# A change to a kernel

A Trainium2 kernel in raw Bass. Each change is traced through the code before it is run; then its result is given, and at the end why.

## The inputs

From the reference program:

~~~python
kernel_name = 'mk_vit_tower_postln_d1_tok_img1024_r4_32d1c8'
~~~

The reference program's inputs, by name, type and shape:

~~~text
x: float32 [16, 3, 96, 96]
L0_tok_ln1_w: float32 [768]
L0_tok_W: float32 [256, 768]
L0_tok_ln2_w: float32 [256]
L0_attn_Wq: float32 [2048, 256]
L0_attn_Wk: float32 [2048, 256]
L0_attn_Wv: float32 [2048, 256]
L0_attn_Wo: float32 [256, 2048]
L0_attn_lambda_q1: float32 [8, 128]
L0_attn_lambda_k1: float32 [8, 128]
L0_attn_lambda_q2: float32 [8, 128]
L0_attn_lambda_k2: float32 [8, 128]
L0_attn_rms_scale: float32 [256]
L0_ffn_Wg: float32 [256, 8]
L0_ffn_W1: float32 [8, 256, 352]
L0_ffn_W2: float32 [8, 256, 352]
L0_ffn_W3: float32 [8, 352, 256]
L0_ffn_Ws1: float32 [256, 704]
L0_ffn_Ws2: float32 [256, 704]
L0_ffn_Ws3: float32 [704, 256]
~~~

## The kernel

This version passes the check below. Parts that the changes do not touch are left out, as marked.

~~~python
from contextlib import ExitStack
import concourse.bass as bass
from concourse import mybir
F32 = mybir.dt.float32
F32R = mybir.dt.float32r
U32 = mybir.dt.uint32
ACT = mybir.ActivationFunctionType
ALU = mybir.AluOpType
AX_X = mybir.AxisListType.X
P = 128
IMAGES = 16
IMG_TOK = 36
TOK = IMAGES * IMG_TOK
TILES = 5
TROWS = [min(P, TOK - P * t) for t in range(TILES)]
D = 256
DC = D // P
PATCH = 768
KC = PATCH // P
HEADS = 8
# ... lines 21 to 27 stand in the diff
SHARED0 = 64
CHUNKS = 28
SHARED_CHUNKS = 6
EPS = 1e-5
LAMBDA_INIT = 0.8 - 0.6 * 0.7408182206817179
SCALE = 1.0 / 128 ** 0.5
OUT_C = 1.0 - LAMBDA_INIT
def build(nc, x, tokw, consts, pe_tab, g2, wqk, wv, wo, ident_d, masks, wg, s12, s3, w12, w3, out):
    ctx = ExitStack()
    with ctx:
        def sb(name, shape, dt=F32):
            return ctx.enter_context(nc.sbuf_tensor(name, shape, dt))
        def sem(name):
            return ctx.enter_context(nc.semaphore(name))
        region = sb("region", [P, TILES * PATCH])
        xr = region[:, :].rearrange("p (t f) -> p t f", t=TILES)
        xg_raw = region[0:GRP, 0:2 * GRPS * D].rearrange("p (g d) -> p g d", d=D)
        gates = region[:, 0:4 * TOK].rearrange("p (s n) -> p s n", s=4)
        split_region = sb("split_region", [P, 2 * KC * TOK], F32R)
        xT = [split_region[:, i * KC * TOK:(i + 1) * KC * TOK].rearrange("p (k n) -> p k n", k=KC) for i in range(2)]
        h2T = [split_region[:, i * DC * TOK:(i + 1) * DC * TOK].rearrange("p (k n) -> p k n", k=DC) for i in range(2)]
        base12 = 2 * DC * TOK
# ... lines 50 to 59 left out
        ident = sb("ident", [P, P])
        ones = sb("ones", [P, P])
        pet = sb("pet", [P, TILES, D])
        g2b = sb("g2b", [P, D])
        mask_raw = sb("mask_raw", [2, GRP + HALF])
        mask = sb("mask", [2, GRP + HALF], F32R)
# ... lines 66 to 71 left out
        hT = [sb(f"hT{i}", [P, DC, TOK], F32R) for i in range(2)]
# ... lines 73 to 76 left out
        qk_raw = sb("qk_raw", [P, 2, 4 * D])
        v_raw = sb("v_raw", [P, 2, 2 * D])
        o_raw = sb("o_raw", [P, 2, 2 * D])
        qks = [sb(f"qks{i}", [P, 2, 4 * D], F32R) for i in range(2)]
        vs = [sb(f"vs{i}", [P, 2, 2 * D], F32R) for i in range(2)]
        os_ = [sb(f"os{i}", [P, 2, 2 * D], F32R) for i in range(2)]
        qkT = [sb(f"qkT{i}", [P, 4, HALF], F32R) for i in range(2)]
        prob = sb("prob", [GRP, 2 * GRPS, GRP])
        smax = sb("smax", [GRP, 2 * GRPS])
        ssum = sb("ssum", [GRP, 2 * GRPS])
        rsum = sb("rsum", [GRP, 2 * GRPS])
        attn = sb("attn", [GRP, GRPS, GRP])
        aT = [sb(f"aT{i}", [GRP, HALF], F32R) for i in range(2)]
        axT = [sb(f"axT{i}", [P, DC, HALF], F32R) for i in range(2)]
        oT = [sb(f"oT{i}", [P, 2, DC, TOK], F32R) for i in range(2)]
        sq = sb("sq", [P, DC, HALF])
        sqs = sb("sqs", [P, 2, TOK])
        ms = sb("ms", [P, TILES])
        rinv = sb("rinv", [P, TILES])
        wgr = sb("wgr", [P, DC, EXPERTS])
        wgs = [sb(f"wgs{i}", [P, DC, EXPERTS], F32R) for i in range(2)]
        logit = sb("logit", [P, TILES, EXPERTS])
        top = sb("top", [P, TILES, 8])
        topi = sb("topi", [P, TILES, 8], U32)
        topf = sb("topf", [P, TILES, 2])
        iota = sb("iota", [P, EXPERTS])
# ... lines 103 to 108 stand in the diff
        sil = ffn_rows[:, 0:TOK].rearrange("p (s n) -> p s n", s=2)
        hraw = ffn_rows[:, TOK:2 * TOK].rearrange("p (s n) -> p s n", s=2)
        hh = [a[:, :, :].rearrange("p k d -> p (k d)")[:, 0:TOK].rearrange("p (s n) -> p s n", s=2) for a in tws]
        yT = tw[:, :, :].rearrange("p k d -> p (k d)")[:, 0:DC * TOK].rearrange("p (k n) -> p k n", k=DC)
        ax = tw[:, :, :].rearrange("p k d -> p (k d)")[0:GRP, 0:GRPS * D].rearrange("p (g d) -> p g d", g=GRPS)
        ps = ctx.enter_context(nc.psum_tensor("ps", [P, 8, 512], F32))
        h_dram = nc.dram_tensor("h_scratch", (TOK, D), F32, kind="Internal").ap()
        g_dram = nc.dram_tensor("gate_scratch", (EXPERTS * 11, TOK), F32, kind="Internal").ap()
        ld_const = sem("ld_const")
        ld_mask = sem("ld_mask")
        ld_tw = sem("ld_tw")
        h_stored = sem("h_stored")
        ld_xg = sem("ld_xg")
        g_stored = sem("g_stored")
        out_stored = sem("out_stored")
        mem_ready = sem("mem_ready")
        stat1 = sem("stat1")
        rstd1 = sem("rstd1")
        rstd2 = sem("rstd2")
        rstd3 = sem("rstd3")
# ... lines 129 to 138 left out
        stat2 = sem("stat2")
# ... lines 140 to 175 left out
        pe_o = sem("pe_o")
        act_hi = sem("act_hi")
        act_o = sem("act_o")
        dve_o = sem("dve_o")
        pool_sq = sem("pool_sq")
        pe_stat = sem("pe_stat")
        dve_stat = sem("dve_stat")
        pool_rinv = sem("pool_rinv")
        pe_f = sem("pe_f")
        dve_f = sem("dve_f")
        hi_qk = sem("hi_qk")
        lo_qk = sem("lo_qk")
        hi_v = sem("hi_v")
        lo_v = sem("lo_v")
        hi_o = sem("hi_o")
        lo_o = sem("lo_o")
        stat3 = sem("stat3")
        h2_ready = sem("h2_ready")
        pe_h2t = sem("pe_h2t")
# ... lines 195 to 200 stand in the diff
        pe_gt = sem("pe_gt")
        gt_ready = sem("gt_ready")
        hi_12 = sem("hi_12")
        lo_12 = sem("lo_12")
        hi_3 = sem("hi_3")
        lo_3 = sem("lo_3")
        pe_up = sem("pe_up")
        act_sil = sem("act_sil")
        pool_gate = sem("pool_gate")
        dve_h = sem("dve_h")
        act_h = sem("act_h")
        dve_hl = sem("dve_hl")
        pe_dn = sem("pe_dn")
        y_ready = sem("y_ready")
        pe_yt = sem("pe_yt")
        y_tok = sem("y_tok")
        stat4 = sem("stat4")
        y_done = sem("y_done")
        iota_ready = sem("iota_ready")
        ld_x = [sem(f"ld_x{t}") for t in range(TILES)]
        ld_qk = [sem(f"ld_qk{i}") for i in range(2)]
# ... lines 222 to 227 left out
        def tcols(t):
            return slice(P * t, P * t + TROWS[t])
# ... lines 230 to 232 left out
        def _(sp):
            for t in range(TILES):
                sp.dma_start(xr[0:TROWS[t], t, :], x[P * t:P * t + TROWS[t], :]).then_inc(ld_x[t], 16)
                if t == 0:
                    sp.dma_start(ident[:], ident_d).then_inc(ld_ident, 16)
                    sp.dma_start(cst[:], consts).then_inc(ld_tw, 16)
                    sp.dma_start(tw[:], tokw).then_inc(ld_tw, 16)
            sp.dma_start(qk_raw[:, 0, :], wqk[0, :, :]).then_inc(ld_qk[0], 16)
            sp.dma_start(g2b[:], g2.broadcast_to([P, D])).then_inc(ld_const, 16)
            sp.dma_start(pet[:, 0:4, :], pe_tab[0:512, :].rearrange("(t p) d -> p t d", p=P)).then_inc(ld_const, 16)
            sp.dma_start(pet[0:64, 4, :], pe_tab[512:TOK, :]).then_inc(ld_const, 16)
            sp.dma_start(wgr[:], wg).then_inc(ld_const, 16)
            sp.dma_start(mask_raw[:], masks).then_inc(ld_mask, 16)
            sp.dma_start(qk_raw[:, 1, :], wqk[1, :, :]).then_inc(ld_qk[1], 16)
# ... lines 247 to 249 left out
            for t in range(TILES):
                sp.wait_ge(h_ready, t + 1)
                sp.dma_start(h_dram[P * t:P * t + TROWS[t], :], h[0:TROWS[t], t, :]).then_inc(h_stored, 16)
# ... lines 253 to 258 left out
            def head_pair(i):
                for r in range(2):
                    hd = 2 + 2 * i + r
                    sp.wait_ge(lo_qk, 2 * i + r + 1)
                    sp.dma_start(qk_raw[:, r, :], wqk[bass.ds(hd, 1), :, :].rearrange("a p n -> p (a n)")).then_inc(ld_qk[r], 16)
# ... lines 264 to 269 left out
            def load_gate(i, r):
                for b in range(4):
                    sp.dma_start(gates[32 * b:32 * b + 32, r, :],
                                 g_dram[bass.ds(4 * i + b, 1), :].broadcast_to([32, TOK])).then_inc(ld_g[r], 16)
# ... lines 274 to 281 left out
            sp.dma_start(g_dram.rearrange("(e k) n -> e k n", k=11),
                         gateT[:, :].unsqueeze(1).broadcast_to([EXPERTS, 11, TOK])).then_inc(g_stored, 16)
            load_w(5, 1)
            sp.wait_ge(g_stored, 16)
            for r in range(4):
                load_gate(r, r)
            for c in range(6, 10):
                load_w(c, c % 2)
            def gate_rest(c, r4):
                sp.wait_ge(pool_gate, 2 * (c - 4 - SHARED_CHUNKS) + 2)
                load_gate(c - SHARED_CHUNKS, r4)
                load_w(c, r4 % 2)
            with sp.Fori(0, 4) as i:
                for r in range(4):
                    gate_rest(10 + 4 * i + r, r)
            for r in range(2):
                gate_rest(26 + r, r)
            for t in range(TILES):
                sp.wait_ge(y_done, t + 1)
                sp.dma_start(out[P * t:P * t + TROWS[t], :], h[0:TROWS[t], t, :]).then_inc(out_stored, 16)
            sp.wait_ge(out_stored, 16 * TILES)
        def mm3(o, lhs, rhs, first, last):
            nc.tensor.matmul(o, lhs[0], rhs[0], start=first, stop=False)
            nc.tensor.matmul(o, lhs[0], rhs[1], start=False, stop=False)
# ... lines 306 to 314 stand in the diff
                pe.wait_ge(xn_ready, t + 1)
                if t >= 2:
                    pe.wait_ge(dve_t, 2 * (t - 1))
                for k in range(KC):
                    l = nc.tensor.transpose(ps[:, 2 * (t % 2) + k // 3, P * (k % 3):P * (k % 3) + n],
                                            xr[0:n, t, P * k:P * k + P], ident[0:n, 0:n])
                    if k % 3 == 2:
                        l.then_inc(pe_t, 1)
            def token_product(t):
                n = TROWS[t]
                pe.wait_ge(dve_t, 2 * (t + 1))
                if t == 0:
                    pe.wait_ge(tw_lo, KC)
                if t >= 3:
                    pe.wait_ge(h_part, t - 2)
                for k in range(KC):
                    l = mm3(ps[0:n, 4 + t % 3, 0:D], [a[:, k, tcols(t)] for a in xT], [a[:, k, :] for a in tws],
                            k == 0, k == KC - 1)
                l.then_inc(pe_z, 1)
            def h_transposes(t):
                n = TROWS[t]
                pe.wait_ge(h_ready, t + 1)
                if t >= 1:
                    pe.wait_ge(dve_ht, t)
                for k in range(DC):
                    l = nc.tensor.transpose(ps[:, 7, P * k:P * k + n], h[0:n, t, P * k:P * k + P], ident[0:n, 0:n])
                l.then_inc(pe_ht, 1)
            def lambda_sums():
                pe.wait_ge(mem_ready, 1)
                pe.wait_ge(lam_prod, 1)
# ... lines 345 to 350 stand in the diff
            token_product(1)
            patch_transposes(3)
            token_product(2)
            patch_transposes(4)
            pe.wait_ge(lam_exp, 1)
            h_transposes(0)
            token_product(3)
            h_transposes(1)
            token_product(4)
            h_transposes(2)
            def project(u, it, j):
                hd, hs, bank = u // 2, (u // 2) % 2, j
                if j == 0:
                    pe.wait_ge(lo_qk, hd + 1 + 2 * it)
                    if u <= 1:
                        pe.wait_ge(dve_ht, 3 if u == 0 else TILES)
                if u >= 3:
                    if j < 2:
                        pe.wait_ge(dve_ax, 2 * (u - 3) + j + 1 + 8 * it)
                    else:
                        pe.wait_ge(dve_o, 2 * (u - 3) + j - 1 + 8 * it)
                c0 = (j % 2) * 2 * D + (j // 2) * P
                cols = slice(HALF * (u % 2), HALF * (u % 2) + HALF)
                for k in range(DC):
                    l = mm3(ps[:, bank, 0:HALF], [a[:, hs, c0 + k * D:c0 + k * D + P] for a in qks],
                            [a[:, k, cols] for a in hT], k == 0, k == DC - 1)
                l.then_inc(pe_q, 1)
            def scores(u, it):
# ... lines 379 to 383 left out
                for j in range(2):
                    nc.tensor.matmul(ps[0:GRP, 4 + j, 0:HALF], mask[:, 0:GRP], mask[:, GRP:GRP + HALF], start=True, stop=False)
                    for g in range(GRPS):
                        c = slice(GRP * g, GRP * g + GRP)
                        l = mm3(ps[0:GRP, 4 + j, c], [a[:, 2 * j, c] for a in qkT], [a[:, 2 * j + 1, c] for a in qkT],
                                False, g == GRPS - 1)
                l.then_inc(pe_s, 1)
            def attn_transpose(s, it):
# ... lines 392 to 398 left out
                for g in range(GRPS):
                    l = nc.tensor.transpose(ps[0:GRP, 6, GRP * g:GRP * g + GRP], attn[:, g, :], ident[0:GRP, 0:GRP])
                l.then_inc(pe_pt, 1)
            def attend(u, it):
# ... lines 403 to 405 left out
                for b in range(2):
# ... lines 407 to 410 left out
                    for g in (2 * b, 2 * b + 1):
                        l = mm3(ps[0:GRP, b, D * (g % 2):D * (g % 2) + D], [a[:, GRP * g:GRP * g + GRP] for a in aT],
                                [a[:, GRPS * (u % 2) + g, :] for a in xg], True, True)
                    l.then_inc(pe_av, 1)
            def ax_transposes(u, it):
                pe.wait_ge(act_av, 2 * u + 2 + 8 * it)
                for k in range(DC):
                    for g in range(GRPS):
                        l = nc.tensor.transpose(ps[:, k, GRP * g:GRP * g + GRP], ax[:, g, P * k:P * k + P],
                                                ident[0:GRP, 0:GRP])
                    l.then_inc(pe_ax, 1)
            def values(u, it):
# ... lines 423 to 426 left out
                for e in range(DC):
# ... lines 428 to 431 left out
                    for k in range(DC):
                        l = mm3(ps[:, 2 + e, 0:HALF], [a[:, hs, k * D + P * e:k * D + P * e + P] for a in vs],
                                [a[:, k, :] for a in axT], k == 0, k == DC - 1)
                    l.then_inc(pe_o, 1)
            def sum_squares(hd, t, bank):
                return nc.tensor.matmul(ps[0:TROWS[t], bank, t:t + 1], sqs[:, hd % 2, tcols(t)], ones[:, 0:1],
# ... lines 438 to 445 left out
            def output_tile(hd, t, bank):
                for k in range(DC):
                    l = mm3(ps[0:TROWS[t], bank, 0:D], [a[:, hd % 2, k, tcols(t)] for a in oT],
                            [a[:, hd % 2, k * D:k * D + D] for a in os_], k == 0, k == DC - 1)
                l.then_inc(pe_f, 1)
            def output_tiles(hd, it, tiles):
                for t in tiles:
# ... lines 453 to 457 left out
                    elif t == 1:
                        pe.wait_ge(dve_stat, hd + 1 + 2 * it)
# ... lines 460 to 477 left out
                    square_sums((s - 3) // 2, it)
                if 1 <= s <= UNITS:
                    attend(s - 1, it)
                if s >= 3:
                    if s % 2 == 1:
                        output_tiles((s - 3) // 2, it, (0, 1, 2))
                    else:
                        output_tiles((s - 4) // 2, it, (3, 4))
                if 1 <= s <= UNITS:
                    ax_transposes(s - 1, it)
                if s + 1 < UNITS:
                    scores(s + 1, it)
                if 1 <= s <= UNITS:
                    values(s - 1, it)
            for s in range(0, 4):
                step(s)
            with pe.Fori(0, 2) as i:
                for r in range(4):
                    step(4 + r, i)
# ... lines 497 to 502 stand in the diff
            attend(14, 0)
            output_tiles(6, 0, (2, 3))
            ax_transposes(14, 0)
            output_tiles(6, 0, (4,))
# ... lines 507 to 512 stand in the diff
                l = sum_squares(7, t, 5)
            l.then_inc(pe_stat, 1)
            pe.wait_ge(lo_o, HEADS)
            pe.wait_ge(dve_o, 30)
# ... lines 517 to 522 stand in the diff
                pe.wait_ge(h2_ready, t + 1)
                for k in range(DC):
# ... lines 525 to 530 stand in the diff
            pe.wait_ge(dve_stat, HEADS)
            for t in range(2, TILES):
                l = sum_squares(7, t, 5)
            l.then_inc(pe_stat, 1)
            pe.wait_ge(dve_o, 2 * UNITS)
            pe.wait_ge(dve_f, 36)
            output_tile(7, 2, 6)
# ... lines 538 to 543 stand in the diff
                c, cs, m = v // 2, (v // 2) % 2, up_rows(v // 2)
                cols = slice(HALF * (v % 2), HALF * (v % 2) + HALF)
                if v <= 1:
                    pe.wait_ge(dve_h2t, 3 + 2 * v)
                if v % 2 == 0:
                    pe.wait_ge(lo_12, c + 1 + 2 * it)
                if v >= 2:
                    pe.wait_ge(act_sil, v - 1 + 4 * it)
                for i in range(2):
                    if v >= 2 and i == 1:
                        pe.wait_ge(dve_h, v - 1 + 4 * it)
                    for k in range(DC):
                        l = mm3(ps[0:m, 2 * (v % 2) + i, 0:HALF], [a[:, cs, i, k, 0:m] for a in w12s],
                                [a[:, k, cols] for a in h2T], k == 0, k == DC - 1)
                    l.then_inc(pe_up, 1)
            def down(v, it=0):
                c, cs, m = v // 2, (v // 2) % 2, up_rows(v // 2)
                if v % 2 == 0:
                    pe.wait_ge(lo_3, c + 1 + 2 * it)
                pe.wait_ge(dve_hl, v + 1 + 4 * it)
                for k in range(DC):
                    l = mm3(ps[:, 4 + 2 * (v % 2) + k, 0:HALF], [a[0:m, cs, P * k:P * k + P] for a in w3s],
                            [a[0:m, v % 2, :] for a in hh], c == 0, c == CHUNKS - 1)
                l.then_inc(pe_dn, 1)
# ... lines 568 to 579 stand in the diff
            down(1)
# ... lines 581 to 587 stand in the diff
            for t in range(TILES):
# ... lines 589 to 594 stand in the diff
                    up(6 + r, i)
                    down(4 + r, i)
            for v in range(52, 56):
                if v + 2 < 2 * CHUNKS:
                    up(v + 2)
                down(v)
            for t in range(TILES):
                n = TROWS[t]
                pe.wait_ge(y_ready, 4)
                if t >= 4:
                    pe.wait_ge(y_tok, t - 3)
                for k in range(DC):
                    l = nc.tensor.transpose(ps[0:n, t % 4, P * k:P * k + P], yT[:, k, tcols(t)], ident[:, :])
                l.then_inc(pe_yt, 1)
        @block.scalar
        def _(act):
            def copy(o, i, scale=1.0):
                return nc.scalar.activation(o, i, ACT.Copy, scale=scale)
            def patch_apply(t):
                n = TROWS[t]
                act.wait_ge(nmr_ready, t + 1)
                nc.scalar.activation(xr[0:n, t, :], xr[0:n, t, :], ACT.Identity, bias=nmr[0:n, t:t + 1],
                                     scale=rstd[0:n, t:t + 1]).then_inc(xn_ready, 1)
            def patches_hi(t):
                n = TROWS[t]
                for b in range(2):
                    act.wait_ge(pe_t, 2 * t + b + 1)
                    copy(xT[0][:, 3 * b:3 * b + 3, tcols(t)],
                         ps[:, 2 * (t % 2) + b, 0:384].rearrange("p (k n) -> p k n", k=3)[:, :, 0:n]).then_inc(act_t, 1)
            def h_hi(t):
                n = TROWS[t]
                act.wait_ge(pe_ht, t + 1)
                copy(hT[0][:, :, tcols(t)],
                     ps[:, 7, 0:D].rearrange("p (k n) -> p k n", k=DC)[:, :, 0:n]).then_inc(act_ht, 1)
            patch_apply(0)
            act.wait_ge(ld_tw, 32)
            for k in range(KC):
                copy(tws[0][:, k, :], tw[:, k, :], gam1[:, k:k + 1]).then_inc(tw_hi, 1)
            patches_hi(0)
            patch_apply(1)
            act.wait_ge(pe_lam, 1)
# ... lines 636 to 648 stand in the diff
            def proj_hi(u, it, j):
                act.wait_ge(pe_q, 4 * u + j + 1 + 16 * it)
                copy(qkT[0][:, j, :], ps[:, j, 0:HALF]).then_inc(act_q, 1)
            def step(s, it=0):
                if s + 1 < UNITS:
                    proj_hi(s + 1, it, 0)
                    proj_hi(s + 1, it, 1)
                if 1 <= s <= UNITS:
                    act.wait_ge(pe_pt, s + 4 * it)
                    copy(aT[0][:], ps[0:GRP, 6, 0:HALF]).then_inc(act_pt, 1)
                if s + 1 < UNITS:
                    proj_hi(s + 1, it, 2)
                    proj_hi(s + 1, it, 3)
                if 0 <= s < UNITS:
                    act.wait_ge(dve_sub, s + 1 + 4 * it)
                    nc.scalar.activation(prob[:], prob[:], ACT.Exp, scale=SCALE).then_inc(act_exp, 1)
                if 1 <= s <= UNITS:
                    u = s - 1
                    for b in range(2):
# ... lines 668 to 670 left out
                        copy(ax[:, 2 * b:2 * b + 2, :], ps[0:GRP, b, 0:2 * D].rearrange("p (g d) -> p g d", g=2)).then_inc(act_av, 1)
                if s % 2 == 1 and (s + 3) // 2 < HEADS:
# ... lines 673 to 675 left out
                    act.wait_ge(ld_qk[hd % 2], 16 * (hd // 2 + 1 + it))
                    copy(qks[0][:, hd % 2, :], qk_raw[:, hd % 2, :]).then_inc(hi_qk, 1)
                if s % 2 == 0 and s < UNITS:
# ... lines 679 to 682 left out
                    copy(vs[0][:, hd % 2, :], v_raw[:, hd % 2, :]).then_inc(hi_v, 1)
                if 1 <= s <= UNITS:
                    for k in range(DC):
                        act.wait_ge(pe_ax, 2 * u + k + 1 + 8 * it)
                        copy(axT[0][:, k, :], ps[:, k, 0:HALF]).then_inc(act_ax, 1)
                    for e in range(DC):
                        act.wait_ge(pe_o, 2 * u + e + 1 + 8 * it)
                        copy(oT[0][:, (u // 2) % 2, e, HALF * (u % 2):HALF * (u % 2) + HALF], ps[:, 2 + e, 0:HALF],
# ... lines 691 to 693 left out
                        nc.scalar.activation(sq[:, e, :], ps[:, 2 + e, 0:HALF], ACT.Square).then_inc(act_o, 1)
                if s % 2 == 0 and s < UNITS:
# ... lines 696 to 698 left out
                    copy(os_[0][:, hd % 2, :], o_raw[:, hd % 2, :]).then_inc(hi_o, 1)
# ... lines 700 to 703 left out
            act.wait_ge(ld_qk[1], 16)
            copy(qks[0][:, 1, :], qk_raw[:, 1, :]).then_inc(hi_qk, 1)
            step(0)
            act.wait_ge(ld_xg, 16)
            for i in range(2):
                copy(xg[0][:, GRPS * i:GRPS * i + GRPS, :], xg_raw[:, GRPS * i:GRPS * i + GRPS, :]).then_inc(xg_hi, 1)
# ... lines 710 to 716 left out
            for t in range(TILES):
                n = TROWS[t]
                act.wait_ge(pe_h2t, t + 1)
                copy(h2T[0][:, :, tcols(t)],
                     ps[:, t, 0:D].rearrange("p (k n) -> p k n", k=DC)[:, :, 0:n]).then_inc(act_h2t, 1)
            def silu(v, it=0):
# ... lines 723 to 726 left out
                nc.scalar.activation(sil[0:m, v % 2, :], ps[0:m, 2 * (v % 2), 0:HALF], ACT.Silu).then_inc(act_sil, 1)
            def hidden_hi(v, it=0):
# ... lines 729 to 732 left out
                copy(hh[0][0:m, v % 2, :], hraw[0:m, v % 2, :]).then_inc(act_h, 1)
# ... lines 734 to 744 left out
            for k in range(DC):
                copy(yT[:, k, HALF:TOK], ps[:, 6 + k, 0:HALF]).then_inc(y_ready, 1)
        @block.vector
        def _(dve):
            V = nc.vector
            V.memset(mhalf[:], -0.5)
            V.memset(ones[:], 1.0)
# ... lines 752 to 759 left out
            def tok_weights_lo():
                for k in range(KC):
                    dve.wait_ge(tw_hi, k + 1)
                    V.scalar_tensor_tensor(tws[1][:, k, :], tw[:, k, :], gam1[:, k:k + 1], tws[0][:, k, :].bitcast(F32),
                                           ALU.mult, ALU.subtract).then_inc(tw_lo, 1)
            def patch_norm(t):
                n = TROWS[t]
# ... lines 767 to 772 left out
            def patches_lo(t):
                n = TROWS[t]
                for b in range(2):
                    dve.wait_ge(act_t, 2 * t + b + 1)
                    c = slice(3 * b, 3 * b + 3)
                    V.tensor_tensor(xT[1][:, c, tcols(t)],
                                    ps[:, 2 * (t % 2) + b, 0:384].rearrange("p (k n) -> p k n", k=3)[:, :, 0:n],
                                    xT[0][:, c, tcols(t)].bitcast(F32), ALU.subtract).then_inc(dve_t, 1)
            def token_stats(t):
                n = TROWS[t]
                dve.wait_ge(pe_z, t + 1)
                V.bn_stats(bns[0:n, t, 0, :], ps[0:n, 4 + t % 3, 0:D]).then_inc(stat2, 1)
                dve.wait_ge(stat2, 2 * t + 1)
                dve.wait_ge(xn_ready, t + 1)
                V.bn_aggr(mv[0:n, t, :], bns[0:n, t, 0, :]).then_inc(stat2, 1)
            def token_norm(t):
                n = TROWS[t]
                if t == 0:
                    dve.wait_ge(ld_const, 16 * 4)
                dve.wait_ge(stat2, 2 * t + 2)
                V.scalar_tensor_tensor(h[0:n, t, :], ps[0:n, 4 + t % 3, 0:D], mv[0:n, t, 0:1], g2b[0:n, :],
                                       ALU.subtract, ALU.mult).then_inc(h_part, 1)
                dve.wait_ge(h_part, t + 1)
                dve.wait_ge(rstd2, t + 1)
                V.scalar_tensor_tensor(h[0:n, t, :], h[0:n, t, :], rstd[0:n, t:t + 1], pet[0:n, t, :],
                                       ALU.mult, ALU.add).then_inc(h_ready, 1)
            def h_lo(t):
                n = TROWS[t]
                dve.wait_ge(act_ht, t + 1)
                V.tensor_tensor(hT[1][:, :, tcols(t)],
                                ps[:, 7, 0:D].rearrange("p (k n) -> p k n", k=DC)[:, :, 0:n],
                                hT[0][:, :, tcols(t)].bitcast(F32), ALU.subtract).then_inc(dve_ht, 1)
# ... lines 805 to 828 left out
            V.tensor_tensor(nlam[:], lexp[:, HEADS:2 * HEADS], lexp[:, 0:HEADS], ALU.subtract).then_inc(lam_part, 1)
# ... lines 830 to 833 left out
            s_view = ps[0:GRP, 4:6, 0:HALF].rearrange("p j (g n) -> p j g n", g=GRPS)
# ... lines 835 to 841 left out
            def subtract_max(u, it):
# ... lines 843 to 845 left out
                for j in range(2):
                    l = V.tensor_tensor(p_view[:, j, :, :], s_view[:, j, :, :],
                                        stats_view(smax)[:, j, :].unsqueeze(2).broadcast_to([GRP, GRPS, GRP]), ALU.subtract)
# ... lines 849 to 859 left out
            def proj_lo(u, it, j):
                dve.wait_ge(act_q, 4 * u + j + 1 + 16 * it)
                V.tensor_tensor(qkT[1][:, j, :], ps[:, j, 0:HALF], qkT[0][:, j, :].bitcast(F32),
                                ALU.subtract).then_inc(dve_q, 1)
            def add_tile(t, bank):
                n = TROWS[t]
                V.scalar_tensor_tensor(h[0:n, t, :], ps[0:n, bank, 0:D], rinv[0:n, t:t + 1], h[0:n, t, :],
# ... lines 867 to 875 left out
            def attn_lo(u, it):
                dve.wait_ge(act_pt, u + 1 + 4 * it)
                V.tensor_tensor(aT[1][:], ps[0:GRP, 6, 0:HALF], aT[0][:].bitcast(F32), ALU.subtract).then_inc(dve_pt, 1)
            def mean_squares(rows, cols, bank):
                c = 1.0 / (OUT_C * OUT_C)
                return V.tensor_scalar(ms[0:rows, cols], ps[0:rows, bank, cols], c / D, EPS * c, ALU.mult, ALU.add)
            def ax_lo(u, it):
                for k in range(DC):
                    dve.wait_ge(act_ax, 2 * u + k + 1 + 8 * it)
                    V.tensor_tensor(axT[1][:, k, :], ps[:, k, 0:HALF], axT[0][:, k, :].bitcast(F32),
                                    ALU.subtract).then_inc(dve_ax, 1)
            def o_lo(u, it):
                cols = slice(HALF * (u % 2), HALF * (u % 2) + HALF)
                for e in range(DC):
                    dve.wait_ge(act_o, 2 * u + e + 1 + 8 * it)
                    V.scalar_tensor_tensor(oT[1][:, (u // 2) % 2, e, cols], ps[:, 2 + e, 0:HALF], rms[:, e:e + 1],
                                           oT[0][:, (u // 2) % 2, e, cols].bitcast(F32),
                                           ALU.mult, ALU.subtract).then_inc(dve_o, 1)
            def step(s, it=0):
# ... lines 895 to 904 left out
                if s % 2 == 1 and s >= 3:
# ... lines 906 to 910 left out
                    mean_squares(64, slice(4, 5), 7).then_inc(dve_stat, 1)
# ... lines 912 to 941 left out
            V.tensor_copy(wgs[0][:], wgr[:]).then_inc(wg_split, 1)
            dve.wait_ge(wg_split, 1)
            V.tensor_tensor(wgs[1][:], wgr[:], wgs[0][:].bitcast(F32), ALU.subtract).then_inc(wg_split, 1)
            row_max(0, 0)
            step(0)
            def groups_lo(i):
                g = slice(GRPS * i, GRPS * i + GRPS)
                dve.wait_ge(xg_hi, i + 1)
                V.tensor_tensor(xg[1][:, g, :], xg_raw[:, g, :], xg[0][:, g, :].bitcast(F32), ALU.subtract).then_inc(xg_lo, 1)
# ... lines 951 to 970 left out
            def split3_lo(c, it=0):
                m = up_rows(c)
                dve.wait_ge(hi_3, c + 1 + 2 * it)
                V.tensor_tensor(w3s[1][0:m, c % 2, :], r3[0:m, c % 2, :], w3s[0][0:m, c % 2, :].bitcast(F32),
                                ALU.subtract).then_inc(lo_3, 1)
            def norm_stats(t, done):
                n = TROWS[t]
# ... lines 978 to 980 left out
            def normalise(t):
                n = TROWS[t]
                dve.wait_ge(rstd3, t + 1)
                V.tensor_scalar(h[0:n, t, :], h[0:n, t, :], mv[0:n, t, 0:1], rstd[0:n, t:t + 1],
                                ALU.subtract, ALU.mult).then_inc(h2_ready, 1)
            def h2_lo(t):
                n = TROWS[t]
                dve.wait_ge(act_h2t, t + 1)
                V.tensor_tensor(h2T[1][:, :, tcols(t)],
                                ps[:, t, 0:D].rearrange("p (k n) -> p k n", k=DC)[:, :, 0:n],
                                h2T[0][:, :, tcols(t)].bitcast(F32), ALU.subtract).then_inc(dve_h2t, 1)
# ... lines 992 to 1003 left out
            mean_squares(64, slice(4, 5), 7).then_inc(dve_stat, 1)
# ... lines 1005 to 1014 left out
            mean_squares(P, slice(0, 2), 5).then_inc(dve_stat, 1)
# ... lines 1016 to 1020 left out
            ax_lo(15, 0)
            for t in range(2):
                dve.wait_ge(dve_f, 36 + t)
                norm_stats(t, stat3)
            o_lo(15, 0)
            for t in range(2):
                normalise(t)
            dve.wait_ge(pe_stat, 9)
            mean_squares(P, slice(2, 4), 5)
            mean_squares(64, slice(4, 5), 5).then_inc(dve_stat, 1)
            for t in range(2):
                h2_lo(t)
            dve.wait_ge(pool_rinv, 9)
            for t in range(2, TILES):
                dve.wait_ge(pe_f, 36 + t)
                add_tile(t, (6, 7, 4)[t - 2])
                dve.wait_ge(dve_f, 36 + t)
                norm_stats(t, stat3)
            for t in range(2, TILES):
                normalise(t)
# ... lines 1041 to 1047 stand in the diff
                dve.wait_ge(dve_small, 1)
                for t in range(TILES):
                    l = V.max(top[:, t, :], logit[:, t, :])
                l.then_inc(dve_small, 1)
                dve.wait_ge(dve_small, 2)
                V.tensor_tensor(prb[:, :, 0:1], top[:, :, 1:2], top[:, :, 0:1], ALU.subtract).then_inc(dve_small, 1)
                for t in range(TILES):
                    l = V.max_index(topi[:, t, :], top[:, t, :], logit[:, t, :])
                l.then_inc(dve_small, 1)
                dve.wait_ge(dve_small, 4)
                V.tensor_copy(topf[:], topi[:, :, 0:2]).then_inc(dve_small, 1)
                dve.wait_ge(act_small, 1)
                V.tensor_scalar(prb[:, :, 2:3], prb[:, :, 1:2], 1.0, None, ALU.add).then_inc(dve_small, 1)
                dve.wait_ge(dve_small, 6)
                V.reciprocal(prb[:, :, 2:3], prb[:, :, 2:3]).then_inc(dve_small, 1)
                dve.wait_ge(dve_small, 7)
                V.tensor_tensor(prb[:, :, 3:4], prb[:, :, 1:2], prb[:, :, 2:3], ALU.mult).then_inc(dve_small, 1)
                dve.wait_ge(dve_small, 8)
                for t in range(TILES):
# ... lines 1067 to 1072 left out
            def hidden(v, it=0):
# ... lines 1074 to 1076 left out
                else:
                    dve.wait_ge(pool_gate, v - 2 * SHARED_CHUNKS + 1 + 4 * it)
                dve.wait_ge(pe_up, 2 * v + 2 + 8 * it)
                if v >= 2:
                    dve.wait_ge(act_h, v - 1 + 4 * it)
                    dve.wait_ge(dve_hl, v - 1 + 4 * it)
                V.tensor_tensor(hraw[0:m, v % 2, :], ps[0:m, 2 * (v % 2) + 1, 0:HALF], sil[0:m, v % 2, :],
                                ALU.mult).then_inc(dve_h, 1)
            def hidden_lo(v, it=0):
                m = up_rows(v // 2)
                dve.wait_ge(act_h, v + 1 + 4 * it)
                V.tensor_tensor(hh[1][0:m, v % 2, :], hraw[0:m, v % 2, :], hh[0][0:m, v % 2, :].bitcast(F32),
                                ALU.subtract).then_inc(dve_hl, 1)
            def ffn_step(v, it=0):
                if v % 2 == 1 and v // 2 + 2 < CHUNKS:
                    split12_hi(v // 2 + 2, it)
                hidden(v, it)
                if v % 2 == 1 and v // 2 + 1 < CHUNKS:
                    split3_hi(v // 2 + 1, it)
# ... lines 1096 to 1101 stand in the diff
            for v in range(2, 5):
                ffn_step(v)
            dve.wait_ge(pe_gt, 1)
            V.tensor_copy(gateT[:, 0:384], ps[0:EXPERTS, 0, 0:384])
            V.tensor_copy(gateT[:, 384:TOK], ps[0:EXPERTS, 1, 0:192]).then_inc(gt_ready, 1)
            for v in range(5, 2 * SHARED_CHUNKS):
                ffn_step(v)
            with dve.Fori(0, 10) as i:
                for r in range(4):
                    ffn_step(2 * SHARED_CHUNKS + r, i)
            for v in range(52, 56):
                ffn_step(v)
            dve.wait_ge(pe_dn, 2 * CHUNKS)
            for k in range(DC):
                V.tensor_copy(yT[:, k, 0:HALF], ps[:, 4 + k, 0:HALF]).then_inc(y_ready, 1)
            for t in range(TILES):
                n = TROWS[t]
                dve.wait_ge(pe_yt, t + 1)
                V.tensor_tensor(h[0:n, t, :], ps[0:n, t % 4, 0:D], h[0:n, t, :], ALU.add).then_inc(y_tok, 1)
                dve.wait_ge(y_tok, t + 1)
                norm_stats(t, stat4)
            for t in range(TILES):
                n = TROWS[t]
                dve.wait_ge(rstd4, t + 1)
                V.tensor_scalar(h[0:n, t, :], h[0:n, t, :], mv[0:n, t, 0:1], rstd[0:n, t:t + 1],
                                ALU.subtract, ALU.mult).then_inc(y_done, 1)
        @block.gpsimd
        def _(pool):
            G = nc.gpsimd
            steps = [0]
            def lo(o, i, hi, done):
                return G.tensor_tensor(o, i, hi.bitcast(F32), ALU.subtract).then_inc(done, 1)
            def inv_std(t, done, start, ready):
                pool.wait_ge(done, start + 2 * t + 2)
                n = TROWS[t]
                G.tensor_scalar(mv[0:n, t, 1:2], mv[0:n, t, 1:2], EPS, 1.0, ALU.add, ALU.mult).then_inc(eps_added, 1)
                steps[0] += 1
                pool.wait_ge(eps_added, steps[0])
                G.tensor_tensor(rstd[0:n, t:t + 1], mv[0:n, t, 1:2], mhalf[0:n, 0:1], ALU.pow).then_inc(ready, 1)
            G.iota(iota[:], pattern=[[1, EXPERTS]], base=0, channel_multiplier=0,
                   allow_small_or_imprecise_dtypes=True).then_inc(iota_ready, 1)
            def neg_mean_over_std(t):
                n = TROWS[t]
                inv_std(t, stat1, 0, rstd1)
                G.tensor_scalar(nmr[0:n, t:t + 1], mv[0:n, t, 0:1], -1.0, 1.0, ALU.mult, ALU.mult).then_inc(neg_mean, 1)
                pool.wait_ge(neg_mean, t + 1)
                pool.wait_ge(rstd1, t + 1)
                G.tensor_tensor(nmr[0:n, t:t + 1], nmr[0:n, t:t + 1], rstd[0:n, t:t + 1], ALU.mult).then_inc(nmr_ready, 1)
# ... lines 1150 to 1161 stand in the diff
                G.tensor_tensor(prob[:], prob[:], rsum[:, :].unsqueeze(2).broadcast_to([GRP, 2 * GRPS, GRP]),
                                ALU.mult).then_inc(pool_mul, 1)
                pool.wait_ge(pool_mul, u + 1 + 4 * it)
                if u >= 1:
                    pool.wait_ge(pe_pt, u + 4 * it)
                G.tensor_tensor(attn[:], prob[:, 0:GRPS, :], prob[:, GRPS:2 * GRPS, :], ALU.add).then_inc(pool_attn, 1)
            def add_squares(u, it):
                pool.wait_ge(act_o, 2 * u + 2 + 8 * it)
                G.tensor_tensor(sqs[:, (u // 2) % 2, HALF * (u % 2):HALF * (u % 2) + HALF], sq[:, 0, :], sq[:, 1, :],
                                ALU.add).then_inc(pool_sq, 1)
            def step(s, it=0):
                if s % 2 == 0 and (s + 2) // 2 < HEADS:
                    hd = (s + 2) // 2
                    pool.wait_ge(hi_qk, hd + 1 + 2 * it)
                    lo(qks[1][:, hd % 2, :], qk_raw[:, hd % 2, :], qks[0][:, hd % 2, :], lo_qk)
                if s % 2 == 1 and 0 <= s - 1 < UNITS:
                    hd = (s - 1) // 2
                    pool.wait_ge(hi_v, hd + 1 + 2 * it)
                    lo(vs[1][:, hd % 2, :], v_raw[:, hd % 2, :], vs[0][:, hd % 2, :], lo_v)
                    pool.wait_ge(hi_o, hd + 1 + 2 * it)
                    lo(os_[1][:, hd % 2, :], o_raw[:, hd % 2, :], os_[0][:, hd % 2, :], lo_o)
                if s % 2 == 1 and s >= 3:
                    hd = (s - 3) // 2
                    pool.wait_ge(dve_stat, hd + 1 + 2 * it)
                    if hd >= 1:
                        pool.wait_ge(dve_f, 5 * hd + 10 * it)
                    G.tensor_tensor(rinv[:], ms[:], mhalf[:], ALU.pow).then_inc(pool_rinv, 1)
# ... lines 1189 to 1197 left out
            def split12_lo(c, it=0):
                m = up_rows(c)
                pool.wait_ge(hi_12, c + 1 + 2 * it)
                lo(w12s[1][:, c % 2, :, :, 0:m], r12[:, c % 2, :, :, 0:m], w12s[0][:, c % 2, :, :, 0:m], lo_12)
# ... lines 1202 to 1206 left out
            pool.wait_ge(dve_stat, 7)
            pool.wait_ge(dve_f, 30)
            G.tensor_tensor(rinv[:], ms[:], mhalf[:], ALU.pow).then_inc(pool_rinv, 1)
            pool.wait_ge(hi_v, HEADS)
            lo(vs[1][:, 1, :], v_raw[:, 1, :], vs[0][:, 1, :], lo_v)
            weigh(15, 0)
            pool.wait_ge(hi_o, HEADS)
            lo(os_[1][:, 1, :], o_raw[:, 1, :], os_[0][:, 1, :], lo_o)
            add_squares(14, 0)
            pool.wait_ge(dve_stat, 8)
            pool.wait_ge(dve_f, 35)
            G.tensor_tensor(rinv[:, 0:2], ms[:, 0:2], mhalf[:, 0:2], ALU.pow).then_inc(pool_rinv, 1)
            inv_std(0, stat3, 0, rstd3)
            inv_std(1, stat3, 0, rstd3)
            add_squares(15, 0)
            pool.wait_ge(dve_stat, 9)
            G.tensor_tensor(rinv[:, 2:5], ms[:, 2:5], mhalf[:, 2:5], ALU.pow).then_inc(pool_rinv, 1)
            for t in range(2, TILES):
                inv_std(t, stat3, 0, rstd3)
            def ffn_step(v, it=0):
                if v >= 2 * SHARED_CHUNKS:
# ... lines 1228 to 1232 left out
                    cols = slice(HALF * (v % 2), HALF * (v % 2) + HALF)
                    G.tensor_tensor(sil[:, v % 2, :], sil[:, v % 2, :], gates[:, (c - SHARED_CHUNKS) % 4, cols],
# ... lines 1235 to 1241 left out
            def ffn_step8(v, i):
                c = v // 2
                cols = slice(HALF * (v % 2), HALF * (v % 2) + HALF)
# ... lines 1245 to 1247 left out
                G.tensor_tensor(sil[:, v % 2, :], sil[:, v % 2, :], gates[:, (c - SHARED_CHUNKS) % 4, cols],
# ... lines 1249 to 1256 left out
            for t in range(TILES):
                inv_std(t, stat4, 0, rstd4)
def kernel(**inputs):
# ... lines 1260 to 1265 left out
    a["x"] = c(f["x"].reshape(16, 3, 6, 16, 6, 16).transpose(0, 2, 4, 1, 3, 5).reshape(TOK, PATCH))
# ... lines 1267 to 1281 left out
    a["ident"] = np.eye(P, dtype=np.float32)
    masks = np.zeros((2, GRP + HALF), np.float32)
# ... lines 1284 to 1288 left out
    a["wg"] = c(f["L0_ffn_Wg"].reshape(DC, P, EXPERTS).transpose(1, 0, 2))
# ... lines 1290 to 1299 left out
    order = ["x", "tokw", "consts", "pe_tab", "g2", "wqk", "wv", "wo", "ident", "masks", "wg", "s12", "s3", "w12", "w3"]
    args = [nc.dram_tensor(f"in_{n}", a[n].shape, F32, kind="ExternalInput").ap() for n in order]
    out = nc.dram_tensor("out", (TOK, D), F32, kind="ExternalOutput").ap()
# ... lines 1303 to 1305 left out
~~~

## The check

Each version is built for the chip and then run in the instruction-level simulator with its race detector on. The run must end, and the outputs must be finite and agree with the reference within bounds. A version can fail by a data race, a semaphore race, a deadlock, NaN or inf, wrong values, a read of memory that it has not written, or a refusal by the build. The simulator fills memory that was never written with NaN and refuses most reads of bytes that still belong to an earlier tile.

## Change 1, to the kernel above

~~~diff
--- before.py
+++ after.py
@@ -21,7 +21,6 @@
 HALF = TOK // 2
 GRP = 2 * IMG_TOK
 F_BANK = (6, 7, 6, 7, 6)
-WARM_UP = 15
 GRPS = HALF // GRP
 UNITS = 2 * HEADS
 EXPERTS = 8
@@ -103,6 +102,7 @@
         prb = sb("prb", [P, TILES, 4])
         gate = sb("gate", [P, 2, TILES, EXPERTS])
         gateT = sb("gateT", [EXPERTS, TOK])
+        logitT = sb("logitT", [EXPERTS, TOK])
         r12 = sb("r12", [P, 2, 2, DC, P])
         r3 = sb("r3", [P, 2, D])
         ffn_rows = pet[:, :, :].rearrange("p t d -> p (t d)")
@@ -195,6 +195,7 @@
         act_h2t = sem("act_h2t")
         dve_h2t = sem("dve_h2t")
         pe_route = sem("pe_route")
+        logit_t = sem("logit_t")
         dve_small = sem("dve_small")
         act_small = sem("act_small")
         gate_ready = sem("gate_ready")
@@ -306,9 +307,11 @@
             return nc.tensor.matmul(o, lhs[1], rhs[0], start=False, stop=last)
         @block.tensor
         def _(pe):
+            def keep_busy(n, bank):
+                for _ in range(n):
+                    nc.tensor.matmul(ps[:, bank, 0:P], ones[:, :], ones[:, :], start=True, stop=True)
             pe.wait_ge(mem_ready, 1)
-            for _ in range(WARM_UP):
-                nc.tensor.matmul(ps[:, 7, 0:P], ones[:, :], ones[:, :], start=True, stop=True)
+            keep_busy(16, 7)
             pe.wait_ge(ld_ident, 16)
             def patch_transposes(t):
                 n = TROWS[t]
@@ -345,6 +348,7 @@
                 nc.tensor.matmul(ps[:, 7, 0:2 * HEADS], ones[:, :], lprod[:, :], start=True, stop=True).then_inc(pe_lam, 1)
             patch_transposes(0)
             lambda_sums()
+            keep_busy(20, 6)
             patch_transposes(1)
             token_product(0)
             patch_transposes(2)
@@ -497,6 +501,7 @@
             for s in range(12, 15):
                 step(s)
             attn_transpose(15, 0)
+            keep_busy(8, 0)
             square_sums(6, 0)
             pe.wait_ge(dve_pt, 15)
             output_tiles(6, 0, (0, 1))
@@ -507,6 +512,7 @@
             values(14, 0)
             pe.wait_ge(dve_f, 35)
             attn_transpose(16, 0)
+            keep_busy(8, 0)
             attend(15, 0)
             pe.wait_ge(pool_sq, 15)
             for t in range(2):
@@ -517,6 +523,7 @@
             output_tile(7, 0, 6)
             output_tile(7, 1, 7)
             ax_transposes(15, 0)
+            keep_busy(6, 4)
             values(15, 0)
             def h2_transposes(t):
                 n = TROWS[t]
@@ -525,6 +532,7 @@
                     l = nc.tensor.transpose(ps[:, t, P * k:P * k + n], h[0:n, t, P * k:P * k + P], ident[0:n, 0:n])
                 l.then_inc(pe_h2t, 1)
             pe.wait_ge(dve_ax, 2 * UNITS)
+            keep_busy(8, 0)
             h2_transposes(0)
             h2_transposes(1)
             pe.wait_ge(pool_sq, UNITS)
@@ -538,6 +546,8 @@
             pe.wait_ge(dve_f, 37)
             output_tile(7, 3, 7)
             output_tile(7, 4, 4)
+            pe.wait_ge(dve_stat, 9)
+            keep_busy(8, 5)
             for t in range(2, TILES):
                 h2_transposes(t)
             def up(v, it=0):
@@ -568,12 +578,17 @@
             up(0)
             up(1)
             pe.wait_ge(wg_split, 2)
-            for t in range(TILES):
+            for b in range(2):
                 for k in range(DC):
-                    l = mm3(ps[0:TROWS[t], 6, EXPERTS * t:EXPERTS * t + EXPERTS], [a[:, k, tcols(t)] for a in h2T],
-                            [a[:, k, :] for a in wgs], k == 0, k == DC - 1)
+                    l = mm3(ps[0:EXPERTS, 6 + b, 0:HALF], [a[:, k, :] for a in wgs],
+                            [a[:, k, HALF * b:HALF * b + HALF] for a in h2T], k == 0, k == DC - 1)
             l.then_inc(pe_route, 1)
             up(2)
+            pe.wait_ge(logit_t, 2)
+            for t in range(TILES):
+                l = nc.tensor.transpose(ps[0:TROWS[t], 6, EXPERTS * t:EXPERTS * t + EXPERTS], logitT[:, tcols(t)],
+                                        ident[0:EXPERTS, 0:EXPERTS])
+            l.then_inc(pe_route, 1)
             down(0)
             up(3)
             pe.wait_ge(dve_small, 1)
@@ -581,7 +596,6 @@
             up(4)
             down(2)
             up(5)
-            down(3)
             pe.wait_ge(gate_ready, 1)
             pe.wait_ge(act_sil, 5)
             pe.wait_ge(dve_h, 5)
@@ -589,6 +603,7 @@
                 l = nc.tensor.transpose(ps[0:EXPERTS, t // 3, P * (t % 3):P * (t % 3) + TROWS[t]],
                                         gate[0:TROWS[t], 0, t, :], ident[0:TROWS[t], 0:TROWS[t]])
             l.then_inc(pe_gt, 1)
+            down(3)
             pe.wait_ge(gt_ready, 1)
             with pe.Fori(0, 12) as i:
                 for r in range(4):
@@ -636,13 +651,13 @@
             nc.scalar.activation(lexp[:], ps[:, 7, 0:2 * HEADS], ACT.Exp).then_inc(lam_exp, 1)
             patches_hi(1)
             patch_apply(2)
+            act.wait_ge(ld_qk[0], 16)
+            copy(qks[0][:, 0, :], qk_raw[:, 0, :]).then_inc(hi_qk, 1)
             patch_apply(3)
             patches_hi(2)
             patch_apply(4)
             patches_hi(3)
             h_hi(0)
-            act.wait_ge(ld_qk[0], 16)
-            copy(qks[0][:, 0, :], qk_raw[:, 0, :]).then_inc(hi_qk, 1)
             patches_hi(4)
             h_hi(1)
             h_hi(2)
@@ -1041,7 +1056,7 @@
             for t in range(2, TILES):
                 h2_lo(t)
             def route():
-                dve.wait_ge(pe_route, 1)
+                dve.wait_ge(pe_route, 2)
                 dve.wait_ge(iota_ready, 1)
                 V.tensor_copy(logit[:, 0:4, :], ps[:, 6, 0:32].rearrange("p (t e) -> p t e", e=EXPERTS))
                 V.tensor_copy(logit[0:64, 4, :], ps[0:64, 6, 32:40]).then_inc(dve_small, 1)
@@ -1096,6 +1111,9 @@
                 hidden_lo(v, it)
                 if v % 2 == 1 and v // 2 + 1 < CHUNKS:
                     split3_lo(v // 2 + 1, it)
+            dve.wait_ge(pe_route, 1)
+            for b in range(2):
+                V.tensor_copy(logitT[:, HALF * b:HALF * b + HALF], ps[0:EXPERTS, 6 + b, 0:HALF]).then_inc(logit_t, 1)
             ffn_step(0)
             ffn_step(1)
             route()
@@ -1150,12 +1168,12 @@
             pool.wait_ge(mem_ready, 1)
             for t in range(4):
                 neg_mean_over_std(t)
+            pool.wait_ge(hi_qk, 1)
+            G.tensor_tensor(qks[1][:, 0, 0:2 * D], qk_raw[:, 0, 0:2 * D], qks[0][:, 0, 0:2 * D].bitcast(F32), ALU.subtract)
             inv_std(0, stat2, 0, rstd2)
             neg_mean_over_std(4)
-            inv_std(1, stat2, 0, rstd2)
-            pool.wait_ge(hi_qk, 1)
-            lo(qks[1][:, 0, :], qk_raw[:, 0, :], qks[0][:, 0, :], lo_qk)
-            for t in range(2, TILES):
+            lo(qks[1][:, 0, 2 * D:4 * D], qk_raw[:, 0, 2 * D:4 * D], qks[0][:, 0, 2 * D:4 * D], lo_qk)
+            for t in range(1, TILES):
                 inv_std(t, stat2, 0, rstd2)
             def weigh(u, it):
                 pool.wait_ge(dve_r, u + 1 + 4 * it)
~~~

### Trace

1. The hunks in order.
 - `WARM_UP` is deleted.
 - `logitT` [8, 576] F32 is added in SBUF (2304 bytes per partition).
 - Semaphore `logit_t` is added.
 - `keep_busy(n, bank)` writes `ps[:, bank, 0:128]` from `ones`; 16 calls on bank 7 replace the warm-up.
 - 20 dummies go to bank 6 after `lambda_sums()`.
 - 8 go to bank 0 after `attn_transpose(15, 0)`, and 8 to bank 0 after `attn_transpose(16, 0)`.
 - 6 go to bank 4 after `ax_transposes(15, 0)`.
 - 8 go to bank 0 before `h2_transposes(0)`.
 - A wait `dve_stat` 9 and 8 dummies to bank 5 come after `output_tile(7, 4, 4)`.
 - Router logits become [8, 288] in banks 6 and 7, then PE transposes go to bank 6; `pe_route` now reaches 2.
 - `down(3)` moves behind the gate transposes.
 - ACT's head-0 `hi_qk` copy moves before `patch_apply(3)`.
 - DVE's `route` waits `pe_route` 2, and DVE copies logits to `logitT` before `ffn_step(0)`.
 - Pool splits the head-0 low part into two halves, only the second with `lo_qk`, and `inv_std(1, stat2...)` moves later.

2. Early dummies. Bank 7 is next written by `lambda_sums`, a later PE matmul with `start=True`. Bank 6 first matters at `token_product(2)` (4 + 2 = 6), later on PE with `k == 0` as start. Nobody reads bank 6 before `pe_z` 3. `ones` is covered by `pe.wait_ge(mem_ready, 1)`, as the old loop also needed. Matmuls complete in program order by the Trainium skill's TensorE page, so write after write is ordered. Closed.

3. Could the first bank-0 burst meet a reader? Before it, step(14) issued the projections of unit 15, `attend(13)`, `ax_transposes(13)`, `scores(15)`, `values(13)`. Readers of bank 0 are ACT's `qkT[0]`, `ax` and `axT[0]` copies and DVE's `proj_lo` and `ax_lo`. `ax_transposes` waits `act_av`. `scores(15)` reads both `qkT` halves and `values(13)` reads both `axT` halves, so both depend on the DVE reads; the exact waits are in left-out lines (379-383, 423-431), but their operands are `qkT[1]` and `axT[1]`, the outputs of those bank reads. The second burst stands behind `values(14, 0)` in the same way, and the following `attend` writes with start True.

4. Bank 4 burst: bank 4 held `scores(15)`, read by DVE's row max and `subtract_max`. `attn_transpose(16)` reads `attn` of unit 15, made from `prob` after those reads, and `attend(15)` and `ax_transposes(15)` follow it. The next bank-4 user is `output_tile(7, 4, 4)`, later on PE. The third bank-0 burst follows `pe.wait_ge(dve_ax, 2 * UNITS)` = 32, which is the last `ax_lo(15)` read, itself after the ACT reads through `act_ax`. Both closed.

5. Bank 5 burst. Bank 5 holds `sum_squares(7, t, 5)`, read by `mean_squares(P, slice(2, 4), 5)` without increment and then `mean_squares(64, ...)` with `dve_stat`. Count: hd 0..6 give 7, tiles 0-1 give 8, these give 9. Is the uncounted read covered? The VectorE queue is strict FIFO in the Trainium skill, and the counted op is behind it; Pool's `ms[:, 2:5]` read rests on the same count. Deadlock? DVE reaches 9 after `pe_stat` 9, whose matmul PE issued before `output_tile(7, 2, 6)`, and after `normalise(0..1)`, fed by Pool's `inv_std(0/1)`, and `o_lo(15)`. None needs PE past the new wait. No cycle. Later bank-5 writes are `down(0)` with start at `c == 0`.

6. Router products. Output `ps[0:8, 6+b, 0:288]`, stationary `wgs[:, k, :]` [128, 8], moving 288 columns, within one bank. All h2T columns are needed; `up(1)` has waited `dve_h2t` 5. Banks 6 and 7 last held `output_tile(7, 2, 6)` and `(7, 3, 7)`, read by `add_tile` before `h2_ready` 5. DVE waits `pe_route` 1, copies 288 columns per half into `logitT`, giving `logit_t` 2. All 576 columns and 8 rows are written under that name before PE's `wait_ge(logit_t, 2)`.

7. Transposes to bank 6: [8, n] in, [n, 8] out at column 8t, identity 8x8, t = 4 with n = 64. They overwrite bank 6 only after both copies. DVE's `route` reads 128 rows of columns 0..31 and 64 rows of 32..39: exactly what was written. Then `dve_small` 1 precedes `down(1)`, which opens banks 6 and 7 with start. The bank-7 logits were read before `logit_t` 2. Good.

8. Is there a cycle through DVE's new early wait? PE: up(0), up(1), products (wg_split 2, issued by DVE long before), up(2). The products need no FFN step of DVE. `up(2)` needs `act_sil` 1 and `dve_h` 1; DVE's `hidden(0)` follows the copies, which need only `pe_route` 1. DVE's `ffn_step(1)` needs `pe_up` 4, already issued. `route` needs `pe_route` 2, behind up(2) and `logit_t` 2 only. `down(0)` wants `dve_hl` 1, `up(3)` wants `dve_h` 2, both before `route`. The chain moves forward.

9. Moved `down(3)`. The gate transposes write banks 0 and 1 after `act_sil` 5 and `dve_h` 5, so unit 4's reads are done; up(5) used banks 2 and 3. Does `dve_h` 5 need `down(3)`? `hidden(4)` waits `pe_up` 10, `act_h` 3, `dve_hl` 3. `ffn_step(3)` splits chunk 2 into w3s slot 0, last used by down(1), already issued. ACT's unit-4 `hh` slot was last read by down(2), also issued. After `pe_gt`, `ffn_step(5)` may need down(3), and PE issues that without waiting for `gt_ready`; its `dve_hl` 4 came with `ffn_step(3)`. `gt_ready` still precedes up(6), which reuses bank 0. Closed.

10. `hi_qk` earlier. ACT waits `ld_qk[0]` 16, a load that SP issues with no preceding wait. Pool now waits `hi_qk` 1 after neg_mean 0..3. ACT's path there needs patch_apply(2) (`nmr_ready` 3, done), patches_hi(1) (PE tiles 0-1, no `dve_t` wait) and `pe_lam`. `lam_prod` is made in left-out lines; PE's `lambda_sums` precedes `token_product(0)`, so in the running order it already precedes anything that depends on `stat2`. Hence no dependence on Pool's `inv_std(0, stat2...)`.

11. Pool's uncounted half. PE waits `lo_qk` 1 and reads columns 0..1023 of `qks[1][:, 0, :]`. Columns 0..511 come from an earlier Pool op without increment. Can the later op finish first? The Trainium skill says each Q7 core starts instruction N+1 after finishing its share of N, on its own 16 partitions, and an instruction completes when all eight have drained; both halves use the same partition split. Several Pool ops with waits stand between them as well. SP's reload of `qk_raw[:, 0, :]` hangs on the same count and closes alike. The `steps` counter follows emission order, so `eps_added` values still match.

12. Space: 2304 bytes more. The total cannot be formed, since several allocations are left out; the growth is about 1% of a partition. One further semaphore is small too. No other printed line names `WARM_UP`.

13. Weighing: no printed line yields a race or a cycle. The riskiest access is Pool's uncounted first half of `qks[1]`, closed by the second half's `lo_qk` behind it on the same in-order cores; next is the bank-6 reuse, closed by `pe.wait_ge(logit_t, 2)` and `dve_small` 1. The forecast is that the version passes.

Verdict before the run: it passes the check (chance of passing: 86 in 100).

### Result

The version passed the check.

## Why change 1 passed

A near version failed with a data race:

~~~text
PsumBankConflict: PSUM bank conflict (core 0): PE WRITE(ps) and the earlier DVE READ(ps) both use PSUM bank 5, partitions 0-31, and nothing orders them: the earlier instruction is DVE instruction #375 and engine PE is only synchronized with DVE instructions through #374.
[cut]
~~~

From that version to this one:

~~~diff
--- before.py
+++ after.py
@@ -502,5 +502,5 @@
                 step(s)
             attn_transpose(15, 0)
-            keep_busy(10, 0)
+            keep_busy(8, 0)
             square_sums(6, 0)
             pe.wait_ge(dve_pt, 15)
@@ -513,5 +513,5 @@
             pe.wait_ge(dve_f, 35)
             attn_transpose(16, 0)
-            keep_busy(12, 0)
+            keep_busy(8, 0)
             attend(15, 0)
             pe.wait_ge(pool_sq, 15)
@@ -524,5 +524,5 @@
             output_tile(7, 1, 7)
             ax_transposes(15, 0)
-            keep_busy(8, 5)
+            keep_busy(6, 4)
             values(15, 0)
             def h2_transposes(t):
@@ -533,5 +533,5 @@
                 l.then_inc(pe_h2t, 1)
             pe.wait_ge(dve_ax, 2 * UNITS)
-            keep_busy(12, 0)
+            keep_busy(8, 0)
             h2_transposes(0)
             h2_transposes(1)
@@ -547,5 +547,6 @@
             output_tile(7, 3, 7)
             output_tile(7, 4, 4)
-            keep_busy(10, 5)
+            pe.wait_ge(dve_stat, 9)
+            keep_busy(8, 5)
             for t in range(2, TILES):
                 h2_transposes(t)
~~~

The easiest place to break is bank 5. It holds the head-7 sums of squares, which `mean_squares(..., 5)` reads on DVE while PE adds dummy matmuls. The message states the rule: a PE write and an earlier DVE read of one bank and quadrant need an order. The Trainium skill's PSUM page says the same and adds that the chip does not arbitrate.

The near version wrote bank 5 at two places with no printed wait on those reads: `keep_busy(8, 5)` after `ax_transposes(15, 0)`, and `keep_busy(10, 5)` after `output_tile(7, 4, 4)`. The message does not name the call. The second burst has the same gap: the latest DVE count that PE holds there is `h2_ready` 2, from `normalise(1)`, and the next DVE instruction is `mean_squares(P, slice(2, 4), 5)`. The first burst against `mean_squares(P, slice(0, 2), 5)` fits the message's numbers: the latest DVE count that PE holds there is `dve_pt` 16, from `attn_lo(15, 0)`, and the next DVE instruction is that read.

The passing version closes both. `keep_busy(6, 4)` moves the first to bank 4, whose `s_view` readers feed `prob`, `attn` and so `attn_transpose(16, 0)`. For the second, `pe.wait_ge(dve_stat, 9)` holds PE until the last bank-5 read has signalled: 7 heads, then one count for tiles 0 and 1, then one for tiles 2 to 4. The uncounted `mean_squares(P, slice(2, 4), 5)` is earlier on the same FIFO queue. Behaviour on a chip: not run.

The trace in hindsight. The forecast was right. Step 5 tied the bank-5 burst to `pe.wait_ge(dve_stat, 9)` and counted 7, 8, 9 correctly. Step 4 closed the other place, bank 4. Step 13 ranked Pool's uncounted half of `qks[1]` as riskiest; the near run shows bank 5 was the place that broke. Step 3 rested partly on left-out waits in `scores` and `values`, and step 10 on the left-out making of `lam_prod`; the pass bears those out in the simulator only.

To carry over. When dummy matmuls are added to keep PE busy, treat each as a real PSUM write: find the last DVE or ACT read of that bank and the PE wait whose count covers it, or use a bank whose readers are already ordered.
